# A change to a kernel

A Trainium2 kernel in raw Bass. Each change is traced through the code before it is run; then its result is given, and at the end why.

## The inputs

From the reference program:

~~~python
kernel_name = 'mk_decoder_postln_d1_seqx_r8_7aa371'
~~~

The reference program's inputs, by name, type and shape:

~~~text
x: float32 [2, 256, 256]
ctx_512: float32 [2, 512, 64]
L0_attn_Wq_down: float32 [64, 256]
L0_attn_bq_down: float32 [64]
L0_attn_Wkv_down: float32 [64, 256]
L0_attn_bkv_down: float32 [64]
L0_attn_Wq_up: float32 [128, 64]
L0_attn_bq_up: float32 [128]
L0_attn_Wk_up: float32 [128, 64]
L0_attn_bk_up: float32 [128]
L0_attn_Wv_up: float32 [256, 64]
L0_attn_bv_up: float32 [256]
L0_attn_Wo: float32 [256, 256]
L0_attn_bo: float32 [256]
L0_xattn_Wq: float32 [2048, 256]
L0_xattn_w_kc_q: float32 [16, 128, 192]
L0_xattn_w_kc_kv: float32 [16, 128, 64]
L0_xattn_W_qr: float32 [16, 192, 64]
L0_xattn_W_kr: float32 [16, 64, 64]
L0_xattn_Wo: float32 [256, 2048]
L0_ffn_gate: float32 [8, 256]
L0_ffn_expert_bias: float32 [8]
L0_ffn_w1: float32 [8, 128, 256]
L0_ffn_w2: float32 [8, 256, 128]
L0_ffn_w3: float32 [8, 128, 256]
L0_ffn_shared_w1: float32 [128, 256]
L0_ffn_shared_w2: float32 [256, 128]
L0_ffn_shared_w3: float32 [128, 256]
~~~

## The kernel

This version passes the check below. Parts that the changes do not touch are left out, as marked.

~~~python
from contextlib import ExitStack
import concourse.bass as bass
from concourse import mybir
F32 = mybir.dt.float32
F32R = mybir.dt.float32r
BF16 = mybir.dt.bfloat16
ACT = mybir.ActivationFunctionType
ALU = mybir.AluOpType
AX = mybir.AxisListType
P = 128
D = 256
T = 512
NT = T // P
SEQ = 256
NH = 16
HD = 16
NQUAD = NH // 4
NPAIR = NH // 2
LK = 512
DC = 64
NKC = LK // P
NE = 8
EPS = 1e-5
KROWS = 3 * HD
NUNIT = 2 * NPAIR
NGRP = 2 * NQUAD
ALAG = 2
PK = 776
LATE_STACKS = [(0, 3), (1, 0), (1, 1), (1, 2)]
def product_slots():
    slots = {}
    for p in range(NPAIR):
        fast = p < 4
        i, j = (p // 2, 2 * (p % 2)) if fast else (p - 2, 1)
        for step, q, at in [("E", p + 2, j), ("M", p, j if fast else j + 1), ("G", p + 1, j + 1 if fast else j + 2)]:
            if q < NPAIR:
                slots.setdefault((i, at), []).append((step, q))
    return slots
PRODUCTS = product_slots()
SH = 792
LAG = 2
NQ = 2 * LAG + 1
JOBS = ([(0, -1)] + [(0, e) for e in range(4)] + [(1, -1)] + [(0, e) for e in range(4, NE)]
        + [(1, e) for e in range(NE)])
LAST0 = 9
def decoder_layer(nc, xT_in, pk_in, rope_in, spread_in, wE_in, wcT_in, wq_in, bv_up, xn_in, bo, wop_in, wu_in, sh_in,
                  kv_in, w13_in, w2_in, out):
    stack = ExitStack()
    with stack:
        def sb(name, shape, dt=F32, scope=stack):
            return scope.enter_context(nc.sbuf_tensor(name, shape, dt))
        def sem(name):
            return stack.enter_context(nc.semaphore(name))
# ... lines 54 to 66 left out
        x_nat = sb("x_nat", [P, NT, D])
# ... lines 68 to 73 left out
        KA = sb("KA", [P, 2 * LK], F32R)
        KB = sb("KB", [DC + 4, 2 * LK], F32R)
# ... lines 76 to 99 left out
        CT = sb("CT", [P, NQUAD, T], scope=early)
        CN = sb("CN", [P, NQUAD, T], scope=early)
# ... lines 102 to 113 left out
        QS = sb("QS", [P, NPAIR, T], F32R, scope=early)
        KS = sb("KS", [P, NPAIR, T], F32R, scope=early)
# ... lines 116 to 124 left out
        kv_raw, kvc_sb, kvs_sb = kvp[:, 0:8], kvp[:, 8:12], kvp[:, 12:16]
        late = ExitStack()
        ctxn = sb("ctxn", [P, NPAIR, T], scope=late)
        x2 = sb("x2", [P, NT, D], scope=late)
        x2T = sb("x2T", [P, 2, T], scope=late)
        y = sb("y", [P, NT, D], scope=late)
        xe = sb("xe", [P, 2, NE, 2, SEQ], BF16, scope=late)
        pick = sb("pick", [P, NE, P], F32R, scope=late)
        pick_f = sb("pick_f", [P, NE], scope=late)
        gate_rows = sb("gate_rows", [P, 2, SEQ], F32R, scope=late)
        ghl = sb("ghl", [P, NT, 2 * NE], F32R, scope=late)
        gates = sb("gates", [P, 4, SEQ], scope=late)
        sil = sb("sil", [P, 3, SEQ], scope=late)
        hid = sb("hid", [P, 3, SEQ], BF16, scope=late)
        hsh = sb("hsh", [P, 2, SEQ], scope=late)
        before = sb("before", [P, NE, NE], scope=late)
        gexp = sb("gexp", [P, NT, NE], scope=late)
        gsc = sb("gsc", [P, 4, NT, NE], scope=late)
        cmp = sb("cmp", [P, NT, NE, 2, NE], scope=late)
        w13T = sb("w13T", [P, NE, 2, 2, P], BF16, scope=late)
        w2T = sb("w2T", [P, NE, D], BF16, scope=late)
        sb("behind_moe", [P, 4416 - 3584], scope=late)
        QA = sb("QA", [P, NQ, 2, SEQ], F32R, scope=late)
        QB = sb("QB", [DC + 4, NQ, 2, SEQ], F32R, scope=late)
        xmneg = sb("xmneg", [P, 4, 2, 2], scope=late)
        xmhi = sb("xmhi", [P, 4, 2, 2], F32R, scope=late)
        xmsplit = sb("xmsplit", [P, 4, 2, 2, 2], scope=late)
        psums = sb("psums", [P, 2, 512], scope=late)
        xrcp = sb("xrcp", [P, 2, SEQ], scope=late)
        late.close()
        ps = stack.enter_context(nc.psum_tensor("ps", [P, 8, 512], F32))
        ld_x = sem("ld_x")
        ld_pk = sem("ld_pk")
        ld_rope = sem("ld_rope")
        ld_spread = sem("ld_spread")
        ld_bv = sem("ld_bv")
        ld_bo = sem("ld_bo")
# ... lines 162 to 203 left out
        E_ps = sem("E_ps")
        E_out = sem("E_out")
        G_ps = sem("G_ps")
        G_out = sem("G_out")
        M_ps = sem("M_ps")
        M_out = sem("M_out")
        U_ps = sem("U_ps")
        U_out = sem("U_out")
        kv_rot = sem("kv_rot")
        kvT_ps = sem("kvT_ps")
        kvT_sb = sem("kvT_sb")
        kvT_lo = sem("kvT_lo")
        xbo = sem("xbo")
        proj_ps = [sem(f"proj_ps{k}") for k in range(2)]
        r_sb = [sem(f"r_sb{k}") for k in range(3)]
        st_sb = [sem(f"st_sb{k}") for k in range(3)]
        mv_sb = [sem(f"mv_sb{k}") for k in range(3)]
        ve_sb = [sem(f"ve_sb{k}") for k in range(3)]
        rstd_sb = [sem(f"rstd_sb{k}") for k in range(3)]
        norm_sb = [sem(f"norm_sb{k}") for k in range(3)]
        nT_ps = [sem(f"nT_ps{k}") for k in range(2)]
        nT_sb = [sem(f"nT_sb{k}") for k in range(2)]
        q_ps = sem("q_ps")
        qhi_sb = sem("qhi_sb")
        qlo_sb = sem("qlo_sb")
        qzero = sem("qzero")
        xmax_ps = sem("xmax_ps")
        xmax_sb = sem("xmax_sb")
        xmhi_sb = sem("xmhi_sb")
        xmsplit_sb = sem("xmsplit_sb")
        xmT_ps = sem("xmT_ps")
        xm_sb = sem("xm_sb")
        xexp_ps = sem("xexp_ps")
        xexp_sb = sem("xexp_sb")
        xadd_sb = sem("xadd_sb")
        xlast_sb = sem("xlast_sb")
        xsum_done = sem("xsum_done")
        xpv_done = sem("xpv_done")
# ... lines 242 to 261 left out
        def _(sp):
            sp.dma_start(xT[:], xT_in).then_inc(ld_x, 16)
            sp.dma_start(pk[:], pk_in).then_inc(ld_pk, 16)
            sp.dma_start(spread_f[:], spread_in).then_inc(ld_spread, 16)
            sp.dma_start(rope[:], rope_in).then_inc(ld_rope, 16)
            def product_weights(g):
                pairs, hs = slice(2 * g, 2 * g + 2), slice(4 * g, 4 * g + 4)
                sp.dma_start(wE[:, pairs, :], wE_in[:, pairs, :]).then_inc(ld_wg[g], 16)
                sp.dma_start(wcT[:, hs], wcT_in[:, hs]).then_inc(ld_wg[g], 16)
                sp.dma_start(wq[:, hs, :], wq_in[:, hs, :]).then_inc(ld_wg[g], 16)
            product_weights(0)
            sp.dma_start(bv_row[:], bv_up.rearrange("(a n) -> a n", a=1).broadcast_to([P, D])).then_inc(ld_bv, 16)
            product_weights(1)
            product_weights(2)
            product_weights(3)
            sp.dma_start(x_nat[:], xn_in).then_inc(ld_xn, 16)
            sp.dma_start(bo_row[:], bo.rearrange("(a n) -> a n", a=1).broadcast_to([P, D])).then_inc(ld_bo, 16)
            sp.dma_start(WoPT[:], wop_in).then_inc(ld_wop, 16)
            sp.wait_ge(kv_rot, 10)
            for g in range(4):
                hs = slice(4 * g, 4 * g + 4)
                sp.dma_start(wu[:, hs, :], wu_in[:, hs, :]).then_inc(ld_wu[g], 16)
            sp.dma_start(sh[:], sh_in).then_inc(ld_sh, 16)
            out_rows = out.rearrange("b (u p) d -> p (b u) d", p=P)
            for t in range(NT):
                sp.wait_ge(norm_sb[2], t + 1)
                sp.dma_start(out_rows[:, t, :], y[:, t, :]).then_inc(stored, 16)
            sp.wait_ge(stored, 16 * NT)
        @block.gpsimd
        def _(pool):
            g = nc.gpsimd
            pool.dma_start(kvp[:], kv_in).then_inc(ld_kv, 16)
            g.memset(ident[:], 0.0).then_inc(consts, 1)
            pool.wait_ge(consts, 1)
            g.affine_select(out=ident[:], in_=ident[:], pattern=[[-1, P]], compare_op=ALU.not_equal, fill=1.0,
                            base=0, channel_multiplier=1).then_inc(consts, 1)
# ... lines 298 to 323 left out
            for b in range(2):
                bs = slice(NKC * b, NKC * b + NKC)
                H = DC // 2
# ... lines 327 to 340 left out
            for t in range(NT):
                g.tensor_tensor(x_nat[:, t, :], x_nat[:, t, :], bo_row[:], ALU.add).then_inc(xbo, 1)
            def reciprocal_root(k, t):
                pool.wait_ge(mv_sb[k], t + 1)
                g.tensor_tensor(rstd[:, k, t, 0:1], mv[:, k, t, 1:2], eps_col[:], ALU.add).then_inc(ve_sb[k], 1)
                pool.wait_ge(ve_sb[k], t + 1)
                g.tensor_tensor(rstd[:, k, t, 1:2], rstd[:, k, t, 0:1], mhalf[:], ALU.pow).then_inc(rstd_sb[k], 1)
# ... lines 348 to 352 left out
            def blank_maxima(n):
                pool.wait_ge(q_ps, n + 1)
                g.memset(QB[DC:DC + 4, n % NQ, :, :].bitcast(F32), 0.0).then_inc(qzero, 1)
                pool.wait_ge(qzero, n + 1)
            blank_maxima(0)
# ... lines 358 to 399 left out
            def scaled(k):
                pool.wait_ge(gates_sb, k // 2 + 1)
                e = 4 * (k // 2) + 2 + k % 2
                g.tensor_tensor(xe[:, 1, e], x2T[:, :, SEQ:2 * SEQ], gates[:, k, :].unsqueeze(1).broadcast_to([P, 2, SEQ]),
                                ALU.mult).then_inc(xe_pool, 1)
# ... lines 405 to 410 left out
        def up_bank(q):
            return 4 + q % 3
        def gates_bank(b, v):
            return (7, 6)[v % 2] if b == 0 else (7, 1)[v % 2]
        def xe_ready(b, e):
            if b == 0:
                return xe_dve, e + 1
            k = 2 * (e // 4) + e % 2 + 1
            return (xe_pool, k) if e // 2 % 2 else (xe_dve, NE + k)
        def query_bank(n):
            return 5 if n == 1 else 6
        @block.tensor
        def _(pe):
            def bank(k):
                return ps[:, k, :]
            def keep_busy(count, k):
                for _ in range(count):
                    pe.matmul(ps[:, k, 0:2 * P], busy[:, 0:P], busy[:], start=True, stop=True)
# ... lines 429 to 437 left out
            for swap in range(2):
                for kq in range(2):
                    rows = slice(DC * kq, DC * kq + DC)
                    pe.matmul(bank(4 + 2 * kq + swap), WuT[rows, swap, :], lat[rows, :], start=True, stop=True).then_inc(up_ps, 1)
            def values(t0):
                if t0 == 0:
                    pe.wait_ge(half_sb, 1)
                else:
                    pe.wait_ge(v_sb, 1)
                for k in range(2):
                    t = t0 + k
                    mm = pe.matmul(ps[:, 4, k * D:k * D + D], lat[0:DC, t * P:(t + 1) * P], WvT, start=True, stop=True)
                mm.then_inc(v_ps, 1)
            def stack_tiles(n, qs, first_bank):
                half, kq = n // 2, n % 2
                pe.wait_ge(hi_sb, n + 1)
                pe.wait_ge(lo_sb, n + 1)
                for part, src in enumerate([dhi, dlo]):
                    for k, q in enumerate(qs):
                        rows = slice(32 * q, 32 * q + 32)
                        mm = pe.matmul(bank(first_bank + k), spread[rows, kq, part, :], src[rows, kq, half, :], start=(part == 0),
                                       stop=(part == 1), tile_position=(32 * q, 0))
                mm.then_inc(stack_ps, 1)
# ... lines 461 to 468 left out
            def late_stack(m):
                n, s = 2 + m // 2, m % 2
                if m == 0:
                    pe.wait_ge(stack_act, 2)
                    pe.wait_ge(stack_dve, 2)
                elif s == 0:
                    pe.wait_ge(stack_dve, 2 + m // 2)
                else:
                    pe.wait_ge(stack_act, 3 + m // 2)
                stack_tiles(n, range(2 * s, 2 * s + 2), 2)
# ... lines 479 to 493 left out
            def attn_maxT(i):
                if i == 0:
                    pe.wait_ge(consts, 2)
                pe.wait_ge(mpad_sb, i + 1)
                pe.wait_ge(M_out, 2 if i == 0 else min(NPAIR, i + 3))
                for pr in range(2):
                    for u in range(2):
                        mm = pe.transpose(ps[:, 7, pr * SEQ + u * P:pr * SEQ + (u + 1) * P], mpad[:, i % 2, u, pr, :], ident[:])
                mm.then_inc(mT_ps, 1)
            def attn_exp(i, pr):
                b, g = i // NQUAD, i % NQUAD
                n = 2 * i + pr
                if pr == 0:
                    pe.wait_ge(mT_sb, i + 1)
                if n >= 1:
                    pe.wait_ge(exp_sb, 2 * n)
                for kc in range(2):
                    for par in range(2):
                        r = slice(64 * par, 64 * par + KROWS + 2)
                        mm = pe.matmul(ps[:, 2 + par, kc * SEQ:(kc + 1) * SEQ],
                                       KS[r, 2 * g + pr, b * SEQ + kc * P:b * SEQ + (kc + 1) * P],
                                       QS[r, 2 * g + pr, b * SEQ:(b + 1) * SEQ], start=True, stop=True)
                mm.then_inc(exp_ps, 1)
# ... lines 517 to 530 left out
            def attn_sum(i):
                b, g = i // NQUAD, i % NQUAD
                if i == 0:
                    pe.wait_ge(consts, 7)
                pe.wait_ge(ct_sb, i + 1)
                pe.matmul(ps[:, 4, SEQ:2 * SEQ], sel[:], CT[:, g, b * SEQ:(b + 1) * SEQ], start=True, stop=True).then_inc(sum_ps, 1)
            def attn_proj(t, o, gs):
                pe.wait_ge(cn_sb, NQUAD * (t // 2 + 1))
                if t == 0:
                    pe.wait_ge(ld_wop, 16)
                for g in gs:
                    mm = pe.matmul(o, CN[:, g, t * P:(t + 1) * P], WoPT[:, g, :], start=(g == 0), stop=(g == NQUAD - 1))
                if NQUAD - 1 in gs:
                    mm.then_inc(proj_ps[0], 1)
            def normed_T(k, src, t, bank_no):
                pe.wait_ge(norm_sb[k], t + 1)
                for c in range(2):
                    mm = pe.transpose(ps[:, bank_no, c * P:(c + 1) * P], src[:, t, c * P:(c + 1) * P], ident[:])
                mm.then_inc(nT_ps[k], 1)
            def context_T(b):
                if b == 0:
                    pe.wait_ge(kv_rot, 10)
                    pe.wait_ge(consts, 2)
                    pe.wait_ge(v_sb, 2)
                else:
                    pe.wait_ge(kvT_sb, 2)
                    pe.wait_ge(kvT_lo, 1)
                for j in range(NKC):
                    mm = pe.transpose(ps[:, 4, j * P:(j + 1) * P],
                                      kv_dup[:, NKC * b + j, :, :].rearrange("p s d -> p (s d)"), ident[:])
                mm.then_inc(kvT_ps, 1)
            def step_E(p):
                if p % 2 == 0:
                    pe.wait_ge(ld_wg[p // 2], 48)
                if p == 0:
                    pe.wait_ge(rot_sin, 1)
                if p >= 1:
                    pe.wait_ge(E_out, p)
                for c in range(2):
                    mm = pe.matmul(ps[0:96, 5, c * P:(c + 1) * P], wE[:, p, P + 96 * c:P + 96 * c + 96], wE[:, p, 0:P],
                                   start=True, stop=True)
                mm.then_inc(E_ps, 1)
            def step_G(p):
                pe.wait_ge(E_out, p + 1)
                if p == 0:
                    pe.wait_ge(half_sb, 2)
                if p >= 1:
                    pe.wait_ge(G_out, p)
                for k in range(2):
                    for c in range(2):
                        mm = pe.matmul(ps[:, 6, DC * k:DC * k + DC], wcT[:, 2 * p + k, c, :], E_sb[:, p % 2, c, DC * k:DC * k + DC],
                                       start=(c == 0), stop=(c == 1))
                mm.then_inc(G_ps, 1)
            def step_M(p):
# ... lines 585 to 589 left out
                if p in (2, 4, 5, 6, 7):
                    pe.wait_ge(mT_sb, max(1, p - 2))
                for c in range(2):
                    for k in range(2):
# ... lines 594 to 596 left out
            def step_U(v, o):
                pe.wait_ge(ld_wu[v], 16)
                for p in range(2):
                    for k in range(2):
                        h = 4 * v + 2 * p + k
                        mm = pe.matmul(o[DC * k:DC * k + DC, p * D:(p + 1) * D], wu[:, h, D:D + DC], wu[:, h, 0:D],
                                       start=True, stop=True)
                mm.then_inc(U_ps, 1)
# ... lines 605 to 608 left out
            for i in range(NGRP + 1):
                for j in range(4):
# ... lines 611 to 637 left out
                    if i == 6 and j == 1:
                        pe.wait_ge(E_out, NPAIR)
                        step_U(0, bank(5))
                    if i == 7 and j == 1:
                        pe.wait_ge(U_out, 1)
                        step_U(1, bank(5))
                    if i == 7 and j == 2:
                        pe.wait_ge(G_out, NPAIR)
# ... lines 646 to 649 left out
                    if i == 8 and j < 2:
                        if j == 0:
                            pe.wait_ge(max_sb, 2 * NGRP)
                        step_U(2 + j, bank(j))
                    if i == 8 and j >= 2:
                        normed_T(0, x1, j - 2, 8 - j)
            def query(n):
                b, p = n // NPAIR, n % NPAIR
                if n == 0:
                    pe.wait_ge(nT_sb[0], 2)
                    pe.wait_ge(U_out, NPAIR // 2)
                    pe.wait_ge(M_out, NPAIR)
                if n == NPAIR:
                    pe.wait_ge(nT_sb[0], 4)
                if n >= 2:
                    pe.wait_ge(qlo_sb, 2 * n)
                if n >= 3:
                    pe.wait_ge(xm_sb, 2 * (n - 2))
                for c in range(2):
                    mm = pe.matmul(ps[:, query_bank(n), 0:SEQ], M_sb[:, c, p, :], x1T[:, c, b * SEQ:(b + 1) * SEQ], start=(c == 0), stop=(c == 1))
                mm.then_inc(q_ps, 1)
            def xmax(n, r):
                b = n // NPAIR
                hh, qt = r // 2, r % 2
                u = 4 * n + r
                s = n % NQ
                if r == 0:
                    pe.wait_ge(qzero, n + 1)
                    pe.wait_ge(qhi_sb, 4 * n + 4)
                    pe.wait_ge(qlo_sb, 2 * n + 2)
                if u >= 2:
                    pe.wait_ge(xmax_sb, u - 1)
                q = slice(qt * P, qt * P + P)
                o = bank(u % 2)
                pe.matmul(o, QA[:, s, hh, q], KA[:, b * LK:(b + 1) * LK], start=True, stop=False)
                pe.matmul(o, QB[:, s, hh, q], KB[:, b * LK:(b + 1) * LK],
                          start=False, stop=True).then_inc(xmax_ps, 1)
            def xmaxT(n):
                pe.wait_ge(xmsplit_sb, n + 1)
                pe.wait_ge(qlo_sb, 2 * min(NUNIT, n + 3))
                if n >= 1:
                    pe.wait_ge(xm_sb, 2 * n)
                for qt in range(2):
                    mm = pe.transpose(ps[0:4, 6, qt * P:(qt + 1) * P],
                                      xmsplit[:, n % 4, qt, :, :].rearrange("p h s -> p (h s)"), ident[:])
                mm.then_inc(xmT_ps, 1)
            def xexp(n, kc):
                b = n // NPAIR
                u = NKC * n + kc
                s = n % NQ
                if kc == 0:
                    pe.wait_ge(xm_sb, 2 * n + 2)
                if u == 0:
                    pe.wait_ge(exp_sb, 4 * NGRP)
                if u >= 2:
                    pe.wait_ge(xexp_sb, u - 1)
                k0 = b * LK + kc * P
                o = bank(2 + u % 2)
                pe.matmul(o, KA[:, k0:k0 + P], QA[:, s, :, :], start=True, stop=False)
                pe.matmul(o, KB[:, k0:k0 + P], QB[:, s, :, :], start=False, stop=True).then_inc(xexp_ps, 1)
            def xsum(n):
                if n == NUNIT - 1:
                    pe.wait_ge(xlast_sb, NKC - 1)
                else:
                    pe.wait_ge(xadd_sb, 3 * n + 3)
                for hh in range(2):
                    mm = pe.matmul(ps[DC * hh:DC * hh + DC, 4 + n % 2, SEQ:2 * SEQ], ones64[:],
                                   psums[:, n % 2, hh * SEQ:(hh + 1) * SEQ], start=True, stop=True)
                mm.then_inc(xsum_done, 1)
            def xpv(n, kc):
                b = n // NPAIR
                pe.wait_ge(xexp_sb, NKC * n + kc + 1)
                if kc == 0 and n < 2:
                    pe.wait_ge(sums_sb, NGRP)
                if kc == 0 and n >= 2:
                    pe.wait_ge(ctxn_sb, n - 1)
                for hh in range(2):
                    mm = pe.matmul(ps[DC * hh:DC * hh + DC, 4 + n % 2, 0:SEQ], kv_dup[:, NKC * b + kc, 0, :],
                                   probs[:, n % 2, kc, hh * SEQ:(hh + 1) * SEQ], start=(kc == 0), stop=(kc == NKC - 1))
                if kc == NKC - 1:
                    mm.then_inc(xpv_done, 1)
            def out_proj(t, p):
                o = ps[:, 7, 0:SEQ] if t < 2 else ps[:, t - 2, 0:SEQ]
                pe.wait_ge(ctxn_sb, NPAIR * (t // 2) + p + 1)
                if t == 1 and p == 0:
                    pe.wait_ge(r_sb[1], 1)
                if t >= 2 and p == 0:
                    pe.wait_ge(xmax_sb, 4 * NUNIT)
                    pe.matmul(o, ident[:], x1[:, t, :], start=True, stop=False)
                mm = pe.matmul(o, ctxn[:, p, t * P:(t + 1) * P], U_sb[:, p, :], start=(p == 0 and t < 2), stop=(p == NPAIR - 1))
                if p == NPAIR - 1:
                    mm.then_inc(proj_ps[1], 1)
            def gate_scores(b, o):
                pe.wait_ge(ld_sh, 16)
                pe.wait_ge(nT_sb[1], 2 * b + 2)
                for u in range(2):
                    t = 2 * b + u
                    for c in range(2):
                        mm = pe.matmul(o[:, u * NE:(u + 1) * NE], x2T[:, c, t * P:(t + 1) * P], gateT[:, c, :],
                                       start=(c == 0), stop=(c == 1))
                mm.then_inc(gate_ps, 1)
            def gates_T(b, o):
                pe.wait_ge(route[b], 9)
                for u in range(2):
                    mm = pe.transpose(o[0:2 * NE, u * P:(u + 1) * P], ghl[:, 2 * b + u, :].bitcast(F32), ident[:])
                mm.then_inc(rows_ps, 1)
# ... lines 756 to 775 left out
            def base_rows(b, u):
                pe.matmul(ps[:, 2 + b, u * D:(u + 1) * D], ident[:], x2[:, 2 * b + u, :], start=(u == 0), stop=False,
                          skip_group_check=True)
            def up(q):
# ... lines 780 to 791 left out
                for w in range(2):
                    for c in range(2):
                        if e < 0:
                            lhsT, rhs = sw13T[:, w, c, :], x2T[:, c, b * SEQ:(b + 1) * SEQ]
                        else:
                            lhsT, rhs = w13T[:, e, w, c, :], xe[:, b, e, c, :]
                        mm = pe.matmul(ps[:, up_bank(q), w * SEQ:(w + 1) * SEQ], lhsT, rhs, start=(c == 0), stop=(c == 1))
                mm.then_inc(up_done, 1)
            def down(q):
                b, e = JOBS[q]
                pe.wait_ge(hid_sb, q + 1)
                for u in range(2):
                    o = ps[:, 2 + b, u * D:(u + 1) * D]
                    if e < 0:
                        mm = pe.matmul(o, hsh[:, b, u * P:(u + 1) * P], sw2T, start=False, stop=False,
                                       skip_group_check=True)
                    else:
                        mm = pe.matmul(o, hid[:, q % 3, u * P:(u + 1) * P], w2T[:, e, :], start=False,
                                       stop=(e == NE - 1), skip_group_check=True)
                mm.then_inc(down_done, 1)
            query(0)
            query(1)
            for n in range(NUNIT + LAG):
                for r in range(4):
                    if n == 0 and r % 2 == 0:
                        attn_exp(NGRP - 1, r // 2)
                    if n < 3 and r == 0:
                        attn_sum(NGRP - 3 + n)
                    if n < NUNIT:
                        xmax(n, r)
                    if LAG <= n < NUNIT + LAG:
                        xexp(n - LAG, r)
                    if n < 2 and r == 2:
                        attn_pv(NGRP - 2 + n)
                    if n in (3, 4) and r < 2:
                        if n == 3 and r == 0:
                            pe.wait_ge(mT_sb, NGRP)
                        if n == 4 and r == 0:
                            pe.wait_ge(r_sb[0], 3)
                        attn_proj(n - 1, ps[:, 7, 0:D], (2 * r, 2 * r + 1))
                    if n == 5 and r in (1, 3):
                        if r == 1:
                            pe.wait_ge(r_sb[0], NT)
                        else:
                            pe.wait_ge(nT_sb[0], 3)
                        normed_T(0, x1, 2 + r // 2, 7)
                    if n == NE + 4:
                        out_proj(0, 2 * r)
                        out_proj(0, 2 * r + 1)
                    if n == NE + 5 and r >= 1:
                        for p in range(3 * (r - 1), min(3 * r, NPAIR)):
                            out_proj(1, p)
                    if n == NE + 6 and r == 3:
                        normed_T(1, x2, 0, 7)
                    if n == NE + 7 and r == 1:
                        pe.wait_ge(nT_sb[1], 1)
                        normed_T(1, x2, 1, 7)
                    if n == NE + 7 and r == 3:
                        gate_scores(0, ps[:, 7, 0:SEQ])
                    if n == NUNIT:
                        out_proj(2, r)
                        out_proj(3, r)
                    if n == NUNIT and r == 2:
                        gates_T(0, ps[:, 7, 0:SEQ])
                    if n == NUNIT and r == 3:
                        spread_gates(0, 0)
# ... lines 858 to 915 left out
        def _(act):
# ... lines 917 to 923 left out
            def half_out(kq):
                act.wait_ge(lo_sb, kq + 1)
                a.activation(dense[:, kq, 0, :], ps[:, 4 + 2 * kq, :], ACT.Identity,
                             bias=bias_u[:, 2 * kq:2 * kq + 1]).then_inc(half_sb, 1)
            def stack_out(kq, count, pairs, first_bank):
                act.wait_ge(stack_ps, count)
                src = ps[:, first_bank:first_bank + 2, :]
                if kq == 0:
                    a.activation(KS[:, pairs, :], src, ACT.Identity, bias=one_rows).then_inc(stack_act, 1)
                else:
                    a.activation(QS[:, pairs, :], src, ACT.Copy).then_inc(stack_act, 1)
            def rotated_hi(kq):
                act.wait_ge(rot_sb, kq + 1)
                a.activation(dhi[:, kq, 1, :], dense[:, kq, 1, :], ACT.Copy).then_inc(hi_sb, 1)
# ... lines 938 to 941 left out
            def attn_exp(i, pr):
                n = 2 * i + pr
                act.wait_ge(exp_ps, n + 1)
                if pr == 0 and i >= 2:
                    act.wait_ge(pv_done, i - 1)
                for par in range(2):
                    a.activation(probs[:, i % 2, 2 * pr + par, :], ps[:, 2 + par, :], ACT.Exp, scale=0.25).then_inc(exp_sb, 1)
            def attn_sums_out(i):
                act.wait_ge(sum_ps, i + 1)
                if i >= 1:
                    act.wait_ge(rcp_sb, i)
                a.activation(sums[:], ps[:, 4, SEQ:2 * SEQ], ACT.Copy).then_inc(sums_sb, 1)
            def step_E(p):
                act.wait_ge(E_ps, p + 1)
                if p >= 2:
                    act.wait_ge(G_ps, p - 1)
                a.activation(E_sb[:, p % 2].rearrange("p a b -> p (a b)"), ps[0:96, 5, 0:2 * P], ACT.Copy).then_inc(E_out, 1)
            def step_G(p):
                act.wait_ge(G_ps, p + 1)
                if p >= 2:
                    act.wait_ge(M_ps, p - 1)
                a.activation(G_sb[:, p % 2, :], ps[:, 6, 0:P], ACT.Copy).then_inc(G_out, 1)
            def step_M(p):
                act.wait_ge(M_ps, p + 1)
                a.activation(M_sb[:, :, p, :], ps[:, 7, 0:D].rearrange("p (c m) -> p c m", c=2), ACT.Copy).then_inc(M_out, 1)
            def step_U(v, o):
                act.wait_ge(U_ps, v + 1)
                a.activation(U_sb[:, 2 * v:2 * v + 2, :].rearrange("p a b -> p (a b)"), o, ACT.Copy).then_inc(U_out, 1)
            def context_T(b):
                ks = slice(b * LK, (b + 1) * LK)
                act.wait_ge(kvT_ps, b + 1)
                a.activation(KA[:, ks], ps[:, 4, :], ACT.Copy).then_inc(kvT_sb, 1)
                if b == 0:
                    act.wait_ge(ones_ready, 1)
                act.wait_ge(kvT_sb, 2 * b + 1)
                a.activation(KB[0:DC, ks], KA[0:DC, ks].bitcast(F32), ACT.Copy).then_inc(kvT_sb, 1)
            def attn_ct(i):
                b, g = i // NQUAD, i % NQUAD
                act.wait_ge(pv_done, i + 1)
                a.activation(CT[:, g, b * SEQ:(b + 1) * SEQ], ps[:, 4, 0:SEQ], ACT.Copy).then_inc(ct_sb, 1)
            def normed_T(k, dst, t, bank_no):
                act.wait_ge(nT_ps[k], t + 1)
                a.activation(dst[:, :, t * P:(t + 1) * P], ps[:, bank_no, 0:D].rearrange("p (c q) -> p c q", c=2),
                             ACT.Copy).then_inc(nT_sb[k], 1)
# ... lines 986 to 1019 left out
            def query_hi(n):
                act.wait_ge(q_ps, n + 1)
                for rows in range(2):
                    for hh in range(2):
                        h = slice(DC * hh, DC * hh + DC)
                        o = h if rows == 0 else slice(DC * (1 - hh), DC * (1 - hh) + DC)
                        a.activation(QA[o, n % NQ, hh, :], ps[h, query_bank(n), 0:SEQ], ACT.Copy).then_inc(qhi_sb, 1)
            def xexp(n, kc):
                u = NKC * n + kc
                act.wait_ge(xexp_ps, u + 1)
                if kc == 0 and n >= 2:
                    act.wait_ge(xpv_done, n - 1)
                    act.wait_ge(xadd_sb, 3 * n - 3)
                a.activation(probs[:, n % 2, kc, :], ps[:, 2 + u % 2, :], ACT.Exp).then_inc(xexp_sb, 1)
            def gate_exp(b, o):
                act.wait_ge(gate_ps, b + 1)
                a.activation(gexp[:, 2 * b:2 * b + 2].rearrange("p a b -> p (a b)"), o[:, 0:2 * NE], ACT.Tanh,
                             scale=0.5).then_inc(gexp_sb, 1)
            def gates_T(b, o):
                act.wait_ge(rows_ps, b + 1)
                if b == 0:
                    act.wait_ge(pick_set, 5)
                a.activation(gate_rows[0:2 * NE, b, :], o[0:2 * NE, 0:SEQ], ACT.Copy).then_inc(rows_sb, 1)
            def gates_out(v):
                act.wait_ge(gates_ps, 6 if v == 1 else 7)
                a.activation(gates[:, v - 1:v + 1, :].rearrange("p k q -> p (k q)"), ps[:, gates_bank(1, v), :],
                             ACT.Copy).then_inc(gates_sb, 1)
            def silu(q):
                act.wait_ge(up_done, q + 1)
                if q >= 3:
                    act.wait_ge(hid_sb, q - 2)
                a.activation(sil[:, q % 3, :], ps[:, up_bank(q), 0:SEQ], ACT.Silu).then_inc(sil_sb, 1)
            def maxima_rows(n):
                act.wait_ge(xmT_ps, n + 1)
                for hh in range(2):
                    a.activation(QB[DC:DC + 4, n % NQ, hh, :], ps[0:4, 6, 0:SEQ], ACT.Copy,
                                 scale=own_rows[0:4, hh:hh + 1]).then_inc(xm_sb, 1)
            act.wait_ge(mask_set, 3)
            query_hi(0)
# ... lines 1059 to 1099 left out
        def _(dve):
            v = nc.vector
            v.memset(busy[:], 1.0).then_inc(busy_set, 1)
            v.memset(KB[:].bitcast(F32), 1.0).then_inc(ones_ready, 1)
            dve.wait_ge(ld_pk, 16)
            def half_lo(kq):
                dve.wait_ge(hi_sb, kq + 1)
                v.scalar_tensor_tensor(out=dlo[:, kq, 0, :], in0=ps[:, 4 + 2 * kq, :], scalar=bias_u[:, 2 * kq:2 * kq + 1],
                                       in1=dhi[:, kq, 0, :].bitcast(F32), op0=ALU.add, op1=ALU.subtract).then_inc(lo_sb, 1)
            def sine(kq):
                if kq == 0:
                    dve.wait_ge(ld_rope, 16)
                dve.wait_ge(up_ps, 2 + kq + 1)
                v.scalar_tensor_tensor(out=rtmp[:, kq, 0, :].rearrange("p (b t) -> p b t", b=2),
                                       in0=ps[:, 5 + 2 * kq, :].rearrange("p (b t) -> p b t", b=2),
                                       scalar=bias_u[:, 2 * kq + 1:2 * kq + 2],
                                       in1=rope[:, 1:2, :].broadcast_to([P, 2, SEQ]), op0=ALU.add, op1=ALU.mult).then_inc(rot_sin, 1)
            def rotated_lo(kq):
                dve.wait_ge(hi_sb, 2 + kq + 1)
                v.tensor_tensor(dlo[:, kq, 1, :], dense[:, kq, 1, :], dhi[:, kq, 1, :].bitcast(F32),
                                ALU.subtract).then_inc(lo_sb, 1)
            def stack_out(kq, count, pairs):
                dve.wait_ge(stack_ps, count)
                if kq == 0:
                    v.tensor_scalar(KS[:, pairs, :], ps[:, 2:4, :], one_rows, None, ALU.add).then_inc(stack_dve, 1)
                else:
                    v.tensor_copy(QS[:, pairs, :], ps[:, 2:4, :]).then_inc(stack_dve, 1)
            def values(tt):
                dve.wait_ge(v_ps, tt + 1)
                if tt == 0:
                    dve.wait_ge(ld_bv, 16)
                    dve.wait_ge(v_init, 2)
                for k in range(2):
                    ins = v.tensor_tensor(V1[:, 2 * tt + k, :, 0:HD], ps[:, 4, k * D:(k + 1) * D].rearrange("p (h r) -> p h r", r=HD),
                                          bv_row[:].rearrange("p (h r) -> p h r", r=HD), ALU.add)
                ins.then_inc(v_sb, 1)
# ... lines 1136 to 1141 left out
            def context_lo(b):
                ks = slice(b * LK, (b + 1) * LK)
                dve.wait_ge(kvT_sb, 2 * b + 1)
                v.tensor_tensor(KA[DC:P, ks], ps[DC:P, 4, :], KA[DC:P, ks].bitcast(F32), ALU.subtract).then_inc(kvT_lo, 1)
            def attn_norm(i):
                b, g = i // NQUAD, i % NQUAD
                dve.wait_ge(sums_sb, i + 1)
                if i >= 1:
                    dve.wait_ge(cn_sb, i)
                v.reciprocal(rcp[:], sums[:]).then_inc(rcp_sb, 1)
                dve.wait_ge(rcp_sb, i + 1)
                c = slice(b * SEQ, (b + 1) * SEQ)
                v.tensor_tensor(CN[:, g, c], CT[:, g, c], rcp[:], ALU.mult).then_inc(cn_sb, 1)
            def norm_stats(k, t, src, base):
                if k < 2:
                    dve.wait_ge(proj_ps[k], t + 1)
                else:
                    dve.wait_ge(down_done, LAST0 + 1 if t < 2 else len(JOBS))
                if base is not None:
                    v.tensor_tensor(resid[:, t, :], src, base[:, t, :], ALU.add).then_inc(r_sb[k], 1)
                    dve.wait_ge(r_sb[k], t + 1)
                    src = resid[:, t, :]
                v.bn_stats(stats[:, t, :], src).then_inc(st_sb[k], 1)
                dve.wait_ge(st_sb[k], t + 1)
                v.bn_aggr(mv[:, k, t, :], stats[:, t, :]).then_inc(mv_sb[k], 1)
            def norm_apply(k, t, dst, src=None):
                dve.wait_ge(rstd_sb[k], t + 1)
                v.tensor_scalar(dst[:, t, :], resid[:, t, :] if src is None else src, mv[:, k, t, 0:1], rstd[:, k, t, 1:2], ALU.subtract,
                                ALU.mult).then_inc(norm_sb[k], 1)
            def attn_max(i, pr):
                dve.wait_ge(max_ps, 2 * i + pr + 1)
                if pr == 0 and i >= 2:
                    dve.wait_ge(mpad_sb, i - 1)
                v.tensor_reduce(mneg[:, i % 2, :, 2 * pr:2 * pr + 2].rearrange("p u h -> p h u"),
                                ps[:, 0:2, :].rearrange("p h (u k) -> p h u k", u=2), AX.X, ALU.max,
                                negate=True).then_inc(max_sb, 1)
            def max_split(i):
                dve.wait_ge(max_sb, 2 * i + 2)
                if i == 0:
                    dve.wait_ge(mpad_zero, 1)
                if i >= 2:
                    dve.wait_ge(mT_ps, i - 1)
                v.tensor_copy(mhi[:, i % 2], mneg[:, i % 2]).then_inc(mhi_sb, 1)
                dve.wait_ge(mhi_sb, i + 1)
                at = mpad[:, i % 2].rearrange("p u r (h c) -> p u (r h) c", h=2)
                v.tensor_copy(at[:, :, :, KROWS], mhi[:, i % 2].bitcast(F32))
                v.tensor_tensor(at[:, :, :, KROWS + 1], mneg[:, i % 2], mhi[:, i % 2].bitcast(F32), ALU.subtract).then_inc(mpad_sb, 1)
            def max_rows(i):
                b, g = i // NQUAD, i % NQUAD
                dve.wait_ge(mT_ps, i + 1)
                q = QS[:, 2 * g:2 * g + 2, b * SEQ:(b + 1) * SEQ]
                v.tensor_tensor(q, ps[:, 7, :].rearrange("p (s q) -> p s q", s=2), q.bitcast(F32), ALU.add).then_inc(mT_sb, 1)
            for i in range(NGRP + 1):
                for j in range(4):
# ... lines 1196 to 1203 left out
                    if (i, j) == LATE_STACKS[1]:
                        stack_out(0, 4, slice(6, 8))
                    if (i, j) == LATE_STACKS[3]:
                        stack_out(1, 6, slice(6, 8))
                    if i < NGRP and j == 2:
                        max_split(i)
# ... lines 1210 to 1213 left out
                    if i == NGRP - 1 and j >= 2:
                        if j == 2:
                            dve.wait_ge(xbo, NT)
                        norm_stats(0, j - 2, ps[:, 8 - j, 0:D], x_nat)
                    if i == NGRP and j >= 2:
                        norm_apply(0, j - 2, x1)
            def query_lo(n):
                for hh in range(2):
                    dve.wait_ge(qhi_sb, 4 * n + 4)
                    h = slice(DC * hh, DC * hh + DC)
                    v.tensor_tensor(QB[0:DC, n % NQ, hh, :], ps[h, query_bank(n), 0:SEQ], QA[h, n % NQ, hh, :].bitcast(F32),
                                    ALU.subtract).then_inc(qlo_sb, 1)
            def xmax(n, r):
                u = 4 * n + r
                hh, qt = r // 2, r % 2
                dve.wait_ge(xmax_ps, u + 1)
                v.tensor_reduce(xmneg[:, n % 4, qt, hh:hh + 1], ps[:, u % 2, :], AX.X, ALU.max,
                                negate=True).then_inc(xmax_sb, 1)
            def xmax_split(n):
                dve.wait_ge(xmax_sb, 4 * n + 4)
                if n >= 4:
                    dve.wait_ge(xmT_ps, n - 3)
                v.tensor_copy(xmhi[:, n % 4], xmneg[:, n % 4]).then_inc(xmhi_sb, 1)
                dve.wait_ge(xmhi_sb, n + 1)
                v.tensor_copy(xmsplit[:, n % 4, :, :, 0], xmhi[:, n % 4].bitcast(F32))
                v.tensor_tensor(xmsplit[:, n % 4, :, :, 1], xmneg[:, n % 4], xmhi[:, n % 4].bitcast(F32),
                                ALU.subtract).then_inc(xmsplit_sb, 1)
            def xrecip(n):
                dve.wait_ge(xsum_done, n + 1)
                dve.wait_ge(xpv_done, n + 1)
                if n >= 2:
                    dve.wait_ge(ctxn_sb, n - 1)
                v.reciprocal(xrcp[:, n % 2, :], ps[:, 4 + n % 2, SEQ:2 * SEQ]).then_inc(xrcp_sb, 1)
            def xnorm(n):
                b, p = n // NPAIR, n % NPAIR
                dve.wait_ge(xrcp_sb, n + 1)
                v.tensor_tensor(ctxn[:, p, b * SEQ:(b + 1) * SEQ], ps[:, 4 + n % 2, 0:SEQ], xrcp[:, n % 2, :],
                                ALU.mult).then_inc(ctxn_sb, 1)
            def routing(b):
                ts = slice(2 * b, 2 * b + 2)
                dve.wait_ge(gexp_sb, b + 1)
                if b == 0:
# ... lines 1256 to 1268 left out
                dve.wait_ge(route[b], 5)
                v.tensor_reduce(gsc[:, 0, ts], cmp[:, ts].rearrange("p t e s j -> p t e (s j)"), AX.X, ALU.add).then_inc(route[b], 1)
                dve.wait_ge(route[b], 6)
                v.scalar_tensor_tensor(out=gsc[:, 3, ts], in0=gsc[:, 0, ts], scalar=1.5, in1=gsc[:, 1, ts], op0=ALU.is_lt,
# ... lines 1273 to 1277 left out
            def scaled(b, e):
                k = e % 2
                dve.wait_ge(gates_ps, (1, 2, 3, 4, 5, 6, 8)[4 * b + e // 2])
                v.tensor_tensor(xe[:, b, e], x2T[:, :, b * SEQ:(b + 1) * SEQ],
                                ps[:, gates_bank(b, e // 2), k * SEQ:(k + 1) * SEQ].unsqueeze(1).broadcast_to([P, 2, SEQ]),
                                ALU.mult).then_inc(xe_dve, 1)
            query_lo(0)
            query_lo(1)
            for n in range(NUNIT + LAG + 2):
                if n == NPAIR + LAG + 3:
                    norm_stats(1, 0, ps[:, 7, 0:SEQ], x1)
                if n == NPAIR + LAG + 6:
                    routing(0)
                if n < NUNIT:
                    xmax(n, 0)
                if n == NPAIR + LAG + 4:
                    norm_apply(1, 0, x2)
                    norm_stats(1, 1, ps[:, 7, 0:SEQ], x1)
                if n == NPAIR + LAG + 5:
                    norm_apply(1, 1, x2)
                if n in (4, 5):
                    norm_apply(0, n - 2, x1)
                if n < NUNIT:
                    xmax(n, 1)
                if n < NUNIT:
                    xmax(n, 2)
                if n < 3:
                    attn_norm(NGRP - 3 + n)
                if n < NUNIT:
                    xmax(n, 3)
                    xmax_split(n)
                if n in (3, 4):
                    norm_stats(0, n - 1, ps[:, 7, 0:D], x_nat)
                if n >= LAG + 2:
                    xrecip(n - LAG - 2)
                    xnorm(n - LAG - 2)
                if n + 2 < NUNIT:
                    query_lo(n + 2)
                if NUNIT <= n < NUNIT + 2:
                    scaled(0, 2 * (n - NUNIT))
                    scaled(0, 2 * (n - NUNIT) + 1)
                if n == NUNIT + 1:
                    for kc in range(1, NKC):
                        dve.wait_ge(xexp_sb, NKC * (NUNIT - 1) + kc + 1)
                        if kc == 1:
                            dve.wait_ge(xsum_done, NUNIT - 2)
                        else:
                            dve.wait_ge(xlast_sb, kc - 1)
                        s = (NUNIT - 1) % 2
                        v.tensor_tensor(psums[:, s, :], probs[:, s, 0, :] if kc == 1 else psums[:, s, :], probs[:, s, kc, :],
                                        ALU.add).then_inc(xlast_sb, 1)
            def hidden(q):
                dve.wait_ge(sil_sb, q + 1)
                b, e = JOBS[q]
                dst = hsh[:, b, :] if e < 0 else hid[:, q % 3, :]
                if q >= 3:
                    dve.wait_ge(down_done, q - 2)
                v.tensor_tensor(dst, sil[:, q % 3, :], ps[:, up_bank(q), SEQ:2 * SEQ], ALU.mult).then_inc(hid_sb, 1)
# ... lines 1336 to 1338 left out
            for t in (2, 3):
                norm_stats(1, t, ps[:, t - 2, 0:D], None)
            scaled(0, 6)
            scaled(0, 7)
# ... lines 1343 to 1369 left out
def rotary_tables():
# ... lines 1371 to 1375 left out
    rope_c = np.tile(cos.T, (4, 1))
    rope_s = np.concatenate([np.tile(-sin.T, (2, 1)), np.tile(sin.T, (2, 1))], 0)
# ... lines 1378 to 1383 left out
def spread_table():
    import numpy as np
    blocks = [[(0, 1), (2,)], [(0, 2), (1,)]]
    out = np.zeros((4, 32, 2, 2, P), np.float32)
    for kq in range(2):
        for part in range(2):
            for block in blocks[kq][part]:
                for par in range(2):
                    for r in range(HD):
                        out[:, HD * par + r, kq, part, 64 * par + HD * block + r] = 1.0
    return out.reshape(P, 4 * P)
# ... lines 1395 to 1436 left out
def kernel(**inputs):
# ... lines 1438 to 1442 left out
    for name, a in laid_out(inputs).items():
        a = np.ascontiguousarray(a)
        arrays[f"in_{name}"] = a
        args.append(nc.dram_tensor(f"in_{name}", a.shape, mybir.dt.from_np(a.dtype), kind="ExternalInput").ap())
    args.append(nc.dram_tensor("out_0", (2, SEQ, D), F32, kind="ExternalOutput").ap())
# ... lines 1448 to 1451 left out
~~~

## The check

Each version is built for the chip and then run in the instruction-level simulator with its race detector on. The run must end, and the outputs must be finite and agree with the reference within bounds. A version can fail by a data race, a semaphore race, a deadlock, NaN or inf, wrong values, a read of memory that it has not written, or a refusal by the build. The simulator fills memory that was never written with NaN and refuses most reads of bytes that still belong to an earlier tile.

## Change 1, to the kernel above

~~~diff
--- before.py
+++ after.py
@@ -146,6 +146,8 @@
         sb("behind_moe", [P, 4416 - 3584], scope=late)
         QA = sb("QA", [P, NQ, 2, SEQ], F32R, scope=late)
         QB = sb("QB", [DC + 4, NQ, 2, SEQ], F32R, scope=late)
+        QU = sb("QU", [P, 3, SEQ], F32R, scope=late)
+        KU = sb("KU", [P, 2 * LK], F32R, scope=late)
         xmneg = sb("xmneg", [P, 4, 2, 2], scope=late)
         xmhi = sb("xmhi", [P, 4, 2, 2], F32R, scope=late)
         xmsplit = sb("xmsplit", [P, 4, 2, 2, 2], scope=late)
@@ -213,6 +215,7 @@
         kvT_ps = sem("kvT_ps")
         kvT_sb = sem("kvT_sb")
         kvT_lo = sem("kvT_lo")
+        kv_up = sem("kv_up")
         xbo = sem("xbo")
         proj_ps = [sem(f"proj_ps{k}") for k in range(2)]
         r_sb = [sem(f"r_sb{k}") for k in range(3)]
@@ -226,6 +229,7 @@
         q_ps = sem("q_ps")
         qhi_sb = sem("qhi_sb")
         qlo_sb = sem("qlo_sb")
+        qup = [sem(f"qup{k}") for k in range(2)]
         qzero = sem("qzero")
         xmax_ps = sem("xmax_ps")
         xmax_sb = sem("xmax_sb")
@@ -282,6 +286,15 @@
                 hs = slice(4 * g, 4 * g + 4)
                 sp.dma_start(wu[:, hs, :], wu_in[:, hs, :]).then_inc(ld_wu[g], 16)
             sp.dma_start(sh[:], sh_in).then_inc(ld_sh, 16)
+            for b in range(2):
+                ks = slice(b * LK, (b + 1) * LK)
+                sp.wait_ge(qhi_sb, 4)
+                sp.dma_start(KU[DC:P, ks].bitcast(F32), KA[0:DC, ks].bitcast(F32)).then_inc(kv_up, 16)
+            for n in range(2, NUNIT):
+                sp.wait_ge(qlo_sb, 2 * n + 2)
+                if n >= 5:
+                    sp.wait_ge(xmax_ps, 2 * (n - 3) + 2)
+                sp.dma_start(QU[DC:P, n % 3, :].bitcast(F32), QB[0:DC, n % NQ, 1, :].bitcast(F32)).then_inc(qup[n % 2], 16)
             out_rows = out.rearrange("b (u p) d -> p (b u) d", p=P)
             for t in range(NT):
                 sp.wait_ge(norm_sb[2], t + 1)
@@ -668,22 +681,29 @@
                 for c in range(2):
                     mm = pe.matmul(ps[:, query_bank(n), 0:SEQ], M_sb[:, c, p, :], x1T[:, c, b * SEQ:(b + 1) * SEQ], start=(c == 0), stop=(c == 1))
                 mm.then_inc(q_ps, 1)
-            def xmax(n, r):
-                b = n // NPAIR
-                hh, qt = r // 2, r % 2
-                u = 4 * n + r
-                s = n % NQ
-                if r == 0:
+            def xmax(n, qt):
+                b, s = n // NPAIR, n % NQ
+                u = 2 * n + qt
+                if qt == 0:
                     pe.wait_ge(qzero, n + 1)
                     pe.wait_ge(qhi_sb, 4 * n + 4)
                     pe.wait_ge(qlo_sb, 2 * n + 2)
-                if u >= 2:
-                    pe.wait_ge(xmax_sb, u - 1)
+                    if n == 2:
+                        pe.wait_ge(kv_up, 32)
+                    if n >= 2:
+                        pe.wait_ge(qup[n % 2], 16 * (n // 2))
+                if u >= 1:
+                    pe.wait_ge(xmax_sb, u)
                 q = slice(qt * P, qt * P + P)
-                o = bank(u % 2)
-                pe.matmul(o, QA[:, s, hh, q], KA[:, b * LK:(b + 1) * LK], start=True, stop=False)
-                pe.matmul(o, QB[:, s, hh, q], KB[:, b * LK:(b + 1) * LK],
-                          start=False, stop=True).then_inc(xmax_ps, 1)
+                ks = slice(b * LK, (b + 1) * LK)
+                for hh in range(2):
+                    pe.matmul(bank(hh), QA[:, s, hh, q], KA[:, ks], start=True, stop=False)
+                pe.matmul(bank(0), QB[0:DC, s, 0, q], KB[0:DC, ks], start=False, stop=True)
+                if n < 2:
+                    mm = pe.matmul(bank(1), QB[0:DC, s, 1, q], KB[0:DC, ks], start=False, stop=True)
+                else:
+                    mm = pe.matmul(bank(1), QU[DC:P, n % 3, q], KU[DC:P, ks], start=False, stop=True)
+                mm.then_inc(xmax_ps, 1)
             def xmaxT(n):
                 pe.wait_ge(xmsplit_sb, n + 1)
                 pe.wait_ge(qlo_sb, 2 * min(NUNIT, n + 3))
@@ -734,7 +754,7 @@
                 if t == 1 and p == 0:
                     pe.wait_ge(r_sb[1], 1)
                 if t >= 2 and p == 0:
-                    pe.wait_ge(xmax_sb, 4 * NUNIT)
+                    pe.wait_ge(xmax_sb, 2 * NUNIT)
                     pe.matmul(o, ident[:], x1[:, t, :], start=True, stop=False)
                 mm = pe.matmul(o, ctxn[:, p, t * P:(t + 1) * P], U_sb[:, p, :], start=(p == 0 and t < 2), stop=(p == NPAIR - 1))
                 if p == NPAIR - 1:
@@ -817,8 +837,8 @@
                         attn_exp(NGRP - 1, r // 2)
                     if n < 3 and r == 0:
                         attn_sum(NGRP - 3 + n)
-                    if n < NUNIT:
-                        xmax(n, r)
+                    if n < NUNIT and r % 2 == 0:
+                        xmax(n, r // 2)
                     if LAG <= n < NUNIT + LAG:
                         xexp(n - LAG, r)
                     if n < 2 and r == 2:
@@ -842,6 +862,7 @@
                         for p in range(3 * (r - 1), min(3 * r, NPAIR)):
                             out_proj(1, p)
                     if n == NE + 6 and r == 3:
+                        pe.wait_ge(r_sb[1], 2)
                         normed_T(1, x2, 0, 7)
                     if n == NE + 7 and r == 1:
                         pe.wait_ge(nT_sb[1], 1)
@@ -1223,14 +1244,11 @@
                     h = slice(DC * hh, DC * hh + DC)
                     v.tensor_tensor(QB[0:DC, n % NQ, hh, :], ps[h, query_bank(n), 0:SEQ], QA[h, n % NQ, hh, :].bitcast(F32),
                                     ALU.subtract).then_inc(qlo_sb, 1)
-            def xmax(n, r):
-                u = 4 * n + r
-                hh, qt = r // 2, r % 2
-                dve.wait_ge(xmax_ps, u + 1)
-                v.tensor_reduce(xmneg[:, n % 4, qt, hh:hh + 1], ps[:, u % 2, :], AX.X, ALU.max,
-                                negate=True).then_inc(xmax_sb, 1)
+            def xmax(n, qt):
+                dve.wait_ge(xmax_ps, 2 * n + qt + 1)
+                v.tensor_reduce(xmneg[:, n % 4, qt, :], ps[:, 0:2, :], AX.X, ALU.max, negate=True).then_inc(xmax_sb, 1)
             def xmax_split(n):
-                dve.wait_ge(xmax_sb, 4 * n + 4)
+                dve.wait_ge(xmax_sb, 2 * n + 2)
                 if n >= 4:
                     dve.wait_ge(xmT_ps, n - 3)
                 v.tensor_copy(xmhi[:, n % 4], xmneg[:, n % 4]).then_inc(xmhi_sb, 1)
@@ -1297,20 +1315,16 @@
                     norm_apply(1, 1, x2)
                 if n in (4, 5):
                     norm_apply(0, n - 2, x1)
-                if n < NUNIT:
-                    xmax(n, 1)
-                if n < NUNIT:
-                    xmax(n, 2)
                 if n < 3:
                     attn_norm(NGRP - 3 + n)
-                if n < NUNIT:
-                    xmax(n, 3)
-                    xmax_split(n)
-                if n in (3, 4):
-                    norm_stats(0, n - 1, ps[:, 7, 0:D], x_nat)
                 if n >= LAG + 2:
                     xrecip(n - LAG - 2)
                     xnorm(n - LAG - 2)
+                if n in (3, 4):
+                    norm_stats(0, n - 1, ps[:, 7, 0:D], x_nat)
+                if n < NUNIT:
+                    xmax(n, 1)
+                    xmax_split(n)
                 if n + 2 < NUNIT:
                     query_lo(n + 2)
                 if NUNIT <= n < NUNIT + 2:
~~~

### Trace

1. The diff, hunk by hunk.
- `late` scope: new SBUF tensors `QU` [128, 3, 256] and `KU` [128, 1024], F32R, 3072 + 4096 bytes per partition, placed after `QB`; `xmneg` to `xrcp` move up by 7168 bytes.
- New semaphores `kv_up`, `qup[0]`, `qup[1]`.
- SP queue: two DMAs `KA[0:64]` to `KU[64:128]` behind `qhi_sb >= 4`; fourteen DMAs `QB[0:64, n % 5, 1]` to `QU[64:128, n % 3]`.
- PE `xmax`: two calls per unit, each filling banks 0 and 1; `xmax_ps` counts 2 per unit.
- `out_proj`: `xmax_sb` threshold 32.
- PE loop: `xmax` at r = 0 and 2.
- PE loop: new wait `r_sb[1] >= 2` at n = 14, r = 3.
- DVE `xmax`: one reduce over banks 0:2; `xmax_split` waits 2n + 2.
- DVE loop: `xrecip`, `xnorm`, `norm_stats` move ahead of `xmax(n, 1)`.

2. Row tiles and banks in PE `xmax`. The first two matmuls contract over 128 rows, into banks 0 and 1, each with `start=True`. The third uses rows 0:64 into bank 0. For n >= 2 the fourth uses rows 64:128 of `QU` and `KU` into bank 1. The Trainium skill, "PSUM — Partial Sum Buffer", warns that different row tiles cannot write one bank at the same time. The two 64-row tiles write different banks, so they are no conflict. Bank 1 gets the 128-row matmul and later the tile at row 64, which share array rows. One group per bank, output 512 fp32 wide. For n < 2 both 64-row matmuls use rows 0:64. Rows 64:68 of `QB` and `KB` are dropped; `blank_maxima` zeroes those `QB` rows before `xmax`, so the scores are unchanged.

3. Counts. PE `xmax` u waits `xmax_sb >= u`, the reduce of u - 1, which read both banks. DVE waits `xmax_ps >= u + 1`. The last u is 31, so both end at 32, matching `out_proj`. `xmneg[:, n % 4, qt, :]` is [128, 2], and `ps[:, 0:2, :]` reduced along X gives [128, 2], indexed by hh. These agree.

4. `QU` ring. The DMA for n waits `qlo_sb >= 2n + 2`, both writes of `query_lo(n)`. Slot n % 3 was last read by unit n - 3; the wait `xmax_ps >= 2(n - 3) + 2` covers both its calls: n = 5 waits 6 (unit 2 done), n = 15 waits 26 (unit 12 done). PE waits `qup[n % 2] >= 16 * (n // 2)`: n = 2 and n = 3 need 16, n = 4 needs 32, n = 15 needs 112 from the seven DMAs 3, 5, ..., 15. The source slot is rewritten by `query_lo(n + 5)`, which follows DVE's reduce of unit n, itself behind PE's `qup` wait. Closed.

5. Can two DMAs on one `qup` be in flight? The Trainium skill, "DMA: Bandwidth & Descriptors", says a later DMA on a shared semaphore can fill an earlier wait. DMA 4 waits `qlo_sb >= 10`, from `query_lo(4)`, issued in DVE trip n = 2 after `xmax(2, 1)`, which waits `xmax_ps >= 6`; PE passed `qup[0] >= 16` before that. In general DMA n + 2 follows PE's wait for DMA n, so each wait has one way to be met. `kv_up` is waited at the full 32 only.

6. The source of `KU`. `KA[0:64, ks]` is written by ACT `context_T(b)`: `a.activation(KA[:, ks], ps[:, 4, :], ACT.Copy).then_inc(kvT_sb, 1)`. SP does not wait on `kvT_sb`; it waits `qhi_sb >= 4`, incremented by ACT `query_hi(0)`. The calls of ACT `context_T` are left out. The helpers are defined in the first ACT section, ahead of lines 986 to 1019, and `query_hi(0)` opens the later section. Within `context_T(b)`, `act.wait_ge(kvT_sb, 2 * b + 1)` makes ACT observe completion of the `KA` write before continuing, so every later ACT increment, `qhi_sb` included, follows it. For b = 0, `xmax(0)` reads `KA` with only the `qhi_sb` and `qlo_sb` waits; no printed PE line waits on `kvT_sb >= 3` for b = 1 either, which fits both calls standing before `query_hi(0)`. DVE `context_lo` writes only `KA[DC:P]`, disjoint partitions. `KB[0:DC]` is a copy of `KA[0:DC]`, so `KU` holds the needed values.

7. The destination bytes. `late` tensors reuse the space of the `early` scope, whose full list is left out, so the overlap cannot be formed. `QU` and `KU` take the 7168 bytes where `xmneg`, `xmhi`, `xmsplit` (256 bytes), `psums` (4096) and `xrcp` (2048) stood, 6400 in all, plus 768 more. Is the earlier owner finished when `qhi_sb` reaches 4? `query(0)` waits `U_out >= 4`, `M_out >= 8` and `nT_sb[0] >= 2`, so `wu`, the product weights and their readers are done. Still live then, among others: `QS`, `KS` (`attn_exp(7)` at n = 0), `CT`, `CN`, and attention scratch. `behind_moe` pads `QA` to a chosen position, and `QA` is first written by that same `query_hi(0)`; gating `KU` on it places both writes at the same moment. The shifted `xmneg` (first written at n = 0), `psums` and `xrcp` land in 7168 new bytes whose earlier owner is unseen. No printed line shows a live tensor there. The peak is probably set by `early`, also unseen.

8. The new wait `r_sb[1] >= 2`. PE `normed_T(1, x2, 0, 7)` at n = 14, r = 3 overwrites bank 7, which DVE `norm_stats(1, 1)` reads in trip 14 after `xmax(14, 0)`. The old `xmax(14, 3)` waited on the reduce of DVE `xmax(14, 1)`, behind that read. Now `xmax(14, 1)` waits only on reduce (14, 0), so that order is lost and the explicit wait restores it. `norm_stats(1, 1)` needs `proj_ps[1] >= 2`, given at PE n = 13; no cycle.

9. Deadlock after the DVE reorder. `xrecip(n - 4)` now precedes `xmax(n, 1)` and waits `xsum_done` and `xpv_done >= n - 3`. The PE calls of `xsum` and `xpv` are left out. `xexp(n - 4)` ends in PE trip n - 2. DVE blocks PE first at `xmax(n + 1, 0)`, so everything in PE trip n is reachable, provided it needs no later DVE work; the old order needed the same units by early trip n + 1. `norm_stats(0, 2)` at n = 3 needs `attn_proj(2)` at PE n = 3, r = 1, which needs `cn_sb >= 8` from DVE trip 2: reachable. At n = 4, PE waits `r_sb[0] >= 3` from DVE trip 3: met. `out_proj(0)` at n = 12 needs `ctxn_sb >= 8` from `xnorm(7)` in trip 11, now earlier. SP's last `QU` DMA precedes the output stores, which come far later.

10. Legality of the new DMAs. Both sides are bitcast to F32, so no cast is asked of the SP queue; both are SBUF, 64 partitions, contiguous rows. Stationary and moving operands both start at partition 64, which fixes the row tile. Whether the builder accepts F32R matmul operands filled through an F32 view by DMA, the Trainium skill does not say.

11. Weighing. No printed line gives a certain fault. Possible ones, in order: a race of the `KU` DMA or the shifted scratch tensors with unseen `early` tensors, a race on the `KA` read if ACT `context_T(1)` stands later than inferred, a build refusal over F32R. The riskiest new access is the DMA reading `KA[0:DC, ks]`, closed by `act.wait_ge(kvT_sb, 2 * b + 1)` followed by `sp.wait_ge(qhi_sb, 4)`. The forecast is a pass.

Verdict before the run: it passes the check (chance of passing: 60 in 100).

### Result

The version passed the check. It also gave the right result on a Trainium2 chip.

## Why change 1 passed

A near version failed with a data race:

~~~text
PsumBankConflict: PSUM bank conflict (core 0): PE WRITE(ps) and the earlier DVE READ(ps) both use PSUM bank 7, partitions 0-31, and nothing orders them: the earlier instruction is DVE instruction #226 and engine PE is only synchronized with DVE instructions through #225.
Prior Instruction I-3275 : DVE TensorTensor wait:S[proj_ps1]>=2 out=[dt.float32@resid_set+256:[[1024, 128], [1, 256]]] in=[dt.float32@ps_set+3584:[[4096, 128], [1, 256]], dt.float32@x1_set+256:[[1024, 128], [1, 256]]] op=AluOpType.add  update:S[r_sb1]++1
[cut]
~~~

From that version to this one:

~~~diff
--- before.py
+++ after.py
@@ -863,4 +863,5 @@
                             out_proj(1, p)
                     if n == NE + 6 and r == 3:
+                        pe.wait_ge(r_sb[1], 2)
                         normed_T(1, x2, 0, 7)
                     if n == NE + 7 and r == 1:
~~~

The exposed place is PSUM bank 7 in trip n = 14. DVE `norm_stats(1, 1, ps[:, 7, 0:SEQ], x1)` reads the `out_proj(1, p)` result there, and PE `normed_T(1, x2, 0, 7)` then overwrites it. The transpose's own wait, `norm_sb[1] >= 1`, comes from `norm_apply(1, 0, x2)`, the DVE instruction just before that read, so it does not cover it.

In the original kernel PE `xmax(14, 3)` (u = 59) waited `xmax_sb >= 58`, the reduce of DVE `xmax(14, 1)`, which stands after the read. After the change PE's last such wait in that trip is `xmax_sb >= 29`, the reduce of `xmax(14, 0)`, before the read. `pe.wait_ge(r_sb[1], 2)` restores the order.

The near version lacks that line. Its message names I-3275, with `wait:S[proj_ps1]>=2` and `update:S[r_sb1]++1`, reading `ps_set+3584`, which is 7 × 512. PE is synchronized through #225 and the read is #226. The PE instruction is cut from the message, but the one line that differs stands directly before this transpose, and the next PE write to bank 7, `normed_T(1, x2, 1, 7)`, waits `norm_sb[1] >= 2`, which comes after the read; so the writer is this transpose.

The rule is in the message and in the Trainium skill, "PSUM — Partial Sum Buffer": two engines on one bank and quadrant need a semaphore; where the accesses coincide the chip raises a collision error and reads can return wrong data. The near version on a chip: not run.

The trace in hindsight. Step 8 decided it: it named the lost order on bank 7 and the wait that restores it, the pair the near version's message points to. No step's conclusion is found false; step 6 says PE `xmax(0)` has only the `qhi_sb` and `qlo_sb` waits, but the code also has `pe.wait_ge(qzero, n + 1)`, which does not bear on `KA`. Steps 6, 7 and 9 rested on left-out lines: the calls of ACT `context_T`, the `early` tensor list, and the PE calls of `xsum` and `xpv`. The pass settles these for the check: no race on the `KA` read, none reported for `KU`, `QU` or the shifted scratch tensors, no deadlock from the DVE reorder. It also settles step 10, since the build accepted the F32R operands filled by DMA through an F32 view, and the chip run gave the right result.

To carry over. When a change merges or reduces a loop's semaphore waits, list the other PSUM banks and buffers that the old waits ordered in passing, by finding which instruction of the other engine each old and new threshold reaches. A bank overwritten after such a wait must still be ordered after its reader, for example by a wait on the reader's own increment.
